# A change to a kernel

A Trainium2 kernel in raw Bass for eight cores. Each change is traced through the code before it is run; then its result is given, and at the end why.

## The inputs

From the reference program:

~~~python
kernel_name = 'mk_seq_preln_d1_jaxref_2048_3bf881'
def setup_inputs(seed: int = 0):
    np.random.seed(seed)
    _w = jnp.asarray
    def _L0_attn_setup():
        import jax, jax.numpy as jnp
        import numpy as np
        HIDDEN = 2048
        NUM_HEADS = 16
        HEAD_DIM = HIDDEN // NUM_HEADS
        RANK = 64
        BATCH = 1
        SEQ = 2048
        key = jax.random.key(seed)
        k1, k2, k3, k4, k5 = jax.random.split(key, 5)
        s_in = 0.02
        return {'hidden_states': jax.random.normal(k1, (BATCH, SEQ, HIDDEN), jnp.float32), 'Wq': jax.random.normal(k2, (RANK, HIDDEN), jnp.float32) * s_in, 'Wk': jax.random.normal(k3, (RANK, HIDDEN), jnp.float32) * s_in, 'Wv': jax.random.normal(k4, (HIDDEN, HIDDEN), jnp.float32) * s_in, 'Wo': jax.random.normal(k5, (HIDDEN, HIDDEN), jnp.float32) * s_in}
    _L0_attn_in = _L0_attn_setup()
    def _L0_ffn_setup():
        import jax, jax.numpy as jnp
        import numpy as np
        B, S, D, H = (4, 2048, 2048, 8192)
        def fwht(x):
            orig_shape = x.shape
            n = orig_shape[-1]
            x = x.reshape(-1, n)
            h = 1
            while h < n:
                xb = x.reshape(-1, n // (2 * h), 2, h)
                a = xb[:, :, 0, :]
                b = xb[:, :, 1, :]
                x = jnp.stack([a + b, a - b], axis=2).reshape(-1, n)
                h *= 2
            scale = jnp.asarray(1.0 / np.sqrt(n), dtype=x.dtype)
            return (x * scale).reshape(orig_shape)
        key = jax.random.key(seed)
        kx, k1, k2, k3 = jax.random.split(key, 4)
        x = jax.random.normal(kx, (B, S, D), dtype=jnp.float32)
        W1 = jax.random.normal(k1, (H, D), dtype=jnp.float32) * (1.0 / np.sqrt(D))
        W2 = jax.random.normal(k2, (D, H), dtype=jnp.float32) * (1.0 / np.sqrt(H))
        W3 = jax.random.normal(k3, (H, D), dtype=jnp.float32) * (1.0 / np.sqrt(D))
        return {'x': x, 'W1': W1, 'W2': W2, 'W3': W3}
    _L0_ffn_in = _L0_ffn_setup()
    _d = {
        "L0_attn_hidden_states": _L0_attn_in["hidden_states"],
        "L0_attn_Wq": _L0_attn_in["Wq"],
        "L0_attn_Wk": _L0_attn_in["Wk"],
        "L0_attn_Wv": _L0_attn_in["Wv"],
        "L0_attn_Wo": _L0_attn_in["Wo"],
        "L0_ffn_W1": _L0_ffn_in["W1"],
        "L0_ffn_W2": _L0_ffn_in["W2"],
        "L0_ffn_W3": _L0_ffn_in["W3"],
    }
    _x0 = _d["L0_attn_hidden_states"]
    _d["L0_attn_hidden_states"] = jax.random.normal(jax.random.fold_in(jax.random.key(seed), 1), (2, 4096, 2048), dtype=_x0.dtype)
    del _x0
    return _d
~~~

## The kernel

This version passes the check below.

~~~python
import numpy as np
import ml_dtypes
import concourse.bass as bass
import concourse.mybir as mybir
from concourse.bass_utils import run_bass_kernel_spmd
from contextlib import ExitStack
F32 = mybir.dt.float32
BF16 = mybir.dt.bfloat16
U8 = mybir.dt.uint8
AF = mybir.ActivationFunctionType
ALU = mybir.AluOpType
AX = mybir.AxisListType.X
D = 2048
S = 4096
HD = 8192
NJ = S // 128
NG = NJ // 4
OWN = 1024
NI = OWN // 128
NA = HD // 128
EPS = 1e-5
FWHT_SCALE = 1.0 / float(np.sqrt(HD))
KB = 1024
UNITS = [(0, 0), (1, 0), (0, 1), (1, 1)] + [(a, tt) for a in range(2, NA) for tt in range(2)]
UNIT_OF = {at: u for u, at in enumerate(UNITS)}
def build_program():
    nc = bass.Bass("TRN2", target_bir_lowering=False)
    xT = nc.dram_tensor("xT", [NJ, 128, D], F32, kind="ExternalInput").ap()
    wqkH = nc.dram_tensor("wqkH", [128, 16 * 128], F32, kind="ExternalInput").ap()
    wvH = nc.dram_tensor("wvH", [16, 128, 16 * 128], F32, kind="ExternalInput").ap()
    woH = nc.dram_tensor("woH", [4, 128, 4 * D], F32, kind="ExternalInput").ap()
    w1H = nc.dram_tensor("w1H", [NA, 128, 16 * 128], F32, kind="ExternalInput").ap()
    w3H = nc.dram_tensor("w3H", [NA, 128, 16 * 128], F32, kind="ExternalInput").ap()
    w2H = nc.dram_tensor("w2H", [64, 128, 4 * 512], F32, kind="ExternalInput").ap()
    h128_in = nc.dram_tensor("h128", [128, 128], BF16, kind="ExternalInput").ap()
    h64p_in = nc.dram_tensor("h64p", [128, 128], BF16, kind="ExternalInput").ap()
    idt_in = nc.dram_tensor("idt", [128, 128], BF16, kind="ExternalInput").ap()
    out = nc.dram_tensor("out", [OWN, D], F32, kind="ExternalOutput").ap()
    x2_dram = nc.dram_tensor("x2_scratch", [OWN, D], F32, kind="Internal").ap()
    es = ExitStack()
    with es:
        def sb(name, shape, dtype):
            return es.enter_context(nc.sbuf_tensor(name, shape, dtype))
        def sem(name):
            return es.enter_context(nc.semaphore(name))
        def sems(name, n):
            return [sem(f"{name}{i}") for i in range(n)]
        idt = sb("idt_t", [128, 128], BF16)
        h128 = sb("h128_t", [128, 128], BF16)
        h64p = sb("h64p_t", [128, 128], BF16)
        onesf = sb("onesf", [128, 1], F32)
        eps_t = sb("eps_t", [128, 1], F32)
        bn = [sb(f"bn{i}", [128, 4, 6], F32) for i in range(2)]
        mv = sb("mv", [128, NJ, 2], F32)
        lnv = sb("lnv", [128, NJ], F32)
        rstd = sb("rstd", [128, NJ], F32)
        nmr = sb("nmr", [128, NJ], F32)
        mx = sb("mx", [128, 8, NG], F32)
        m_col = sb("m_col", [128, 8], F32)
        m_bf = sb("m_bf", [128, 8], BF16)
        linv = sb("linv", [128, 8], F32)
        pacc = sb("pacc", [128, 512], F32)
        ar = sb("arena", [128, 202 * KB], U8)
        R0, R1, R2, R3 = 0, 128 * KB, 160 * KB, 192 * KB
        def carve(off, dtype, *shape):
            nb = int(np.prod(shape)) * mybir.dt.size(dtype)
            ap = ar[:, off:off + nb].bitcast(dtype)
            if len(shape) == 2:
                ap = ap.rearrange("p (c t) -> p c t", c=shape[0], t=shape[1])
            if len(shape) == 3:
                ap = ap.rearrange("p (b c t) -> p b c t", b=shape[0], c=shape[1], t=shape[2])
            return ap
        y_tok = carve(R0, BF16, 4, NJ, 512)
        wo_sb = carve(R0, BF16, 16, D)
        u_sb = carve(R0 + 64 * KB, BF16, 16, OWN)
        y2n = [carve(R0 + (96 + 4 * i) * KB, BF16, 16, 128) for i in range(2)]
        xb = [carve(R0 + (104 + 8 * i) * KB, F32, 4, 512) for i in range(3)]
        hp = carve(R0, BF16, 64, OWN)
        pt = carve(R1, BF16, NJ, 512)
        wqk = carve(R1, BF16, 16, 128)
        y2 = carve(R1, BF16, 16, OWN)
        yT = [carve(R2 + 16 * KB * i, BF16, 16, 512) for i in range(2)]
        z_sb = carve(R2, BF16, 16, OWN)
        w1_sb = [carve(R2 + 8 * KB * i, BF16, 16, 128) for i in range(4)]
        w3_sb = [carve(R2 + 8 * KB * i + 4 * KB, BF16, 16, 128) for i in range(4)]
        w2_sb = [carve(R2 + 4 * KB * i if i < 8 else R1 + 4 * KB * (i - 8), BF16, 4, 512)
                 for i in range(16)]
        kf = carve(R3, BF16, S)
        qf = carve(R3 + 8 * KB, BF16, OWN)
        wv_sb = [carve(R3, BF16, 16, 128), carve(R3 + 4 * KB, BF16, 16, 128),
                 carve(R0 + 96 * KB, BF16, 16, 128), carve(R0 + 100 * KB, BF16, 16, 128)]
        sg = [carve(R3 + KB * i, BF16, 512) for i in range(4)]
        h1s = [carve(R3 + 4 * KB + 2 * KB * i, BF16, OWN) for i in range(2)]
        x3 = [carve(R3 + 2 * KB * i, F32, 512) for i in range(4)]
        pair = [es.enter_context(nc.psum_tensor(f"pp{i}", [128, 1024], F32)) for i in range(4)]
        bank = [pair[i // 2][:, (i % 2) * 512:(i % 2 + 1) * 512] for i in range(8)]
        bank_t = [b.bitcast(BF16).rearrange("p (c t) -> p c t", c=8, t=128) for b in bank]
        bank_bf = [b.bitcast(BF16) for b in bank]
        s_cst = sem("s_cst")
        s_idt = sem("s_idt")
        s_wqk = sem("s_wqk")
        s_x = sems("s_xld", NJ)
        s_bn = sem("s_bn")
        s_mv = sem("s_mv")
        s_rs = sem("s_rs")
        s_nmr = sem("s_nmr")
        s_nmD = sem("s_nmD")
        s_nmA = sem("s_nmA")
        s_T = sem("s_T")
        s_Te = sem("s_Te")
        s_K = sem("s_K")
        s_kf = sem("s_kf")
        s_S = sem("s_S")
        s_rm = sem("s_rm")
        s_mb = sem("s_mb")
        s_tr = sem("s_tr")
        s_aug = sem("s_aug")
        s_ST = sem("s_ST")
        s_exp = sem("s_exp")
        s_ay = sem("s_ay")
        s_z = sem("s_z")
        s_lred = sem("s_lred")
        s_l = sem("s_l")
        s_linv = sem("s_linv")
        s_wv = sems("s_wv", 4)
        s_v = sem("s_v")
        s_u = sem("s_u")
        s_wo = sems("s_wo", 4)
        s_wom = sem("s_wom")
        s_xb = sems("s_xb", 3)
        s_x2 = sem("s_x2")
        s_bn2 = sem("s_bn2")
        s_mv2 = sem("s_mv2")
        s_rs2 = sem("s_rs2")
        s_y2n = sem("s_y2n")
        s_xst = sems("s_xst", 3)
        s_T2 = sem("s_T2")
        s_y2e = sem("s_y2e")
        s_w1 = sems("s_w1_", 4)
        s_w3 = sems("s_w3_", 4)
        s_g = sem("s_g")
        s_lm = sem("s_lm")
        s_silu = sem("s_silu")
        s_hid = sem("s_hid")
        s_h = sem("s_h")
        s_h1e = sem("s_h1e")
        s_sc = sems("s_sc", 2)
        s_h64 = sem("s_h64")
        s_h2e = sem("s_h2e")
        s_w2 = sems("s_w2_", 16)
        s_w2m = sem("s_w2m")
        s_dn = sem("s_dn")
        s_x2l = sems("s_x2l", 4)
        s_x3 = sem("s_x3")
        s_out = sems("s_out", 4)
        N_CST = 3
        def kf_count(g):
            return g + 1 + min(g + 1, 2)
        def pool_program(e):
            def load_x(jc):
                e.dma_start(out=y_tok[:, :, jc, :],
                            in_=xT[jc, :, :].rearrange("p (b t) -> p b t", b=4, t=512)).then_inc(s_x[jc], 16)
            for jc in range(4):
                load_x(jc)
            e.dma_start(out=wqk.rearrange("p c q -> p (c q)"), in_=wqkH[:, :]).then_inc(s_wqk, 16)
            for jc in range(4, NJ):
                load_x(jc)
            def load_wv(i):
                e.dma_start(out=wv_sb[i % 4].rearrange("p c q -> p (c q)"),
                            in_=wvH[i, :, :]).then_inc(s_wv[i % 4], 16)
            def load_wo(q):
                e.dma_start(out=wo_sb[:, 4 * q:4 * q + 4, :].rearrange("p c o -> p (c o)"),
                            in_=woH[q, :, :]).then_inc(s_wo[q], 16)
            e.wait_ge(s_ST, 32)
            load_wv(0)
            load_wv(1)
            e.wait_ge(s_ay, 20)
            load_wo(0)
            load_wo(1)
            e.wait_ge(s_ay, 24)
            load_wo(2)
            load_wo(3)
            e.wait_ge(s_ay, 32)
            load_wv(2)
            load_wv(3)
            for i in range(4, 16):
                e.wait_ge(s_v, i - 3)
                load_wv(i)
            for a in range(NA):
                if a == 0:
                    e.wait_ge(s_v, 16)
                if a >= 4:
                    e.wait_ge(s_g, UNIT_OF[a - 4, 1] + 1)
                e.dma_start(out=w1_sb[a % 4].rearrange("p c q -> p (c q)"),
                            in_=w1H[a, :, :]).then_inc(s_w1[a % 4], 16)
                if a >= 4:
                    e.wait_ge(s_lm, UNIT_OF[a - 4, 1] + 1)
                e.dma_start(out=w3_sb[a % 4].rearrange("p c q -> p (c q)"),
                            in_=w3H[a, :, :]).then_inc(s_w3[a % 4], 16)
            for q in range(64):
                if q < 8:
                    if q % 2 == 0:
                        e.wait_ge(s_g, UNIT_OF[60 + q // 2, 1] + 1)
                    else:
                        e.wait_ge(s_lm, UNIT_OF[60 + q // 2, 1] + 1)
                elif q < 16:
                    e.wait_ge(s_lm, 128)
                else:
                    ob, bq = divmod(q, 16)
                    e.wait_ge(s_w2m, (2 * ob - 1) * 16 + bq + 1)
                e.dma_start(out=w2_sb[q % 16].rearrange("p c o -> p (c o)"),
                            in_=w2H[q, :, :]).then_inc(s_w2[q % 16], 16)
        def sp_program(e):
            e.dma_start(out=idt[:, :], in_=idt_in[:, :]).then_inc(s_idt, 16)
            e.dma_start(out=h128[:, :], in_=h128_in[:, :]).then_inc(s_idt, 16)
            e.dma_start(out=h64p[:, :], in_=h64p_in[:, :]).then_inc(s_idt, 16)
            def load_xb(ic):
                e.dma_start(out=xb[ic % 3].rearrange("p b t -> p (b t)"),
                            in_=xT[ic, :, :]).then_inc(s_xb[ic % 3], 16)
            e.wait_ge(s_ay, 32)
            for ic in range(3):
                load_xb(ic)
            for ic in range(NI):
                e.wait_ge(s_x2, 4 * ic + 4)
                e.dma_start(out=x2_dram[ic * 128:(ic + 1) * 128, :],
                            in_=xb[ic % 3].rearrange("p b t -> p (b t)")).then_inc(s_xst[ic % 3], 16)
                if ic + 3 < NI:
                    e.wait_ge(s_xst[ic % 3], 16 * (ic // 3 + 1))
                    e.wait_ge(s_y2n, ic + 1)
                    load_xb(ic + 3)
            e.wait_ge(s_xst[0], 48)
            e.wait_ge(s_xst[1], 48)
            e.wait_ge(s_xst[2], 32)
            e.wait_ge(s_wom, 32)
            e.wait_ge(s_y2n, NI)
            e.wait_ge(s_T2, 2 * NI)
            for a in range(NA):
                e.wait_ge(s_h1e, UNIT_OF[a, 1] + 1)
                for s in range(2):
                    e.dma_start(out=hp[s * 64 + a:s * 64 + a + 1, :, :],
                                in_=h1s[a % 2][s * 64:(s + 1) * 64, :]).then_inc(s_sc[a % 2], 16)
            e.wait_ge(s_sc[0], 32 * 32)
            e.wait_ge(s_sc[1], 32 * 32)
            e.wait_ge(s_h, 128)
            for n in range(32):
                p, tc = divmod(n, 4)
                ob, tg = divmod(p, 2)
                tch = tg * 4 + tc
                if n >= 4:
                    e.wait_ge(s_out[n % 4], 16 * (n // 4))
                e.dma_start(out=x3[n % 4],
                            in_=x2_dram[tch * 128:(tch + 1) * 128,
                                        ob * 512:(ob + 1) * 512]).then_inc(s_x2l[n % 4], 16)
            for k in range(4):
                e.wait_ge(s_out[k], 16 * 8)
        def act_program(e):
            def rs(b):
                two = slice(2 * b, 2 * b + 2)
                e.wait_ge(s_mv, 2 * b + 2)
                e.activation(lnv[:, two], mv[:, two, 1], AF.Ln, bias=eps_t[:, :]).then_inc(s_rs, 1)
                e.wait_ge(s_rs, 2 * b + 1)
                e.activation(rstd[:, two], lnv[:, two], AF.Exp, scale=-0.5).then_inc(s_rs, 1)
            def norm_act(jc):
                e.wait_ge(s_nmr, jc // 2 + 1)
                yv = y_tok[:, :, jc, :]
                e.activation(yv, yv, AF.Identity, bias=nmr[:, jc:jc + 1],
                             scale=rstd[:, jc:jc + 1]).then_inc(s_nmA, 1)
            def t_evict(jc):
                g, j4 = divmod(jc, 4)
                if g >= 2 and j4 == 0:
                    e.wait_ge(s_K, g - 1)
                for h in range(2):
                    n = 2 * jc + h
                    e.wait_ge(s_T, n + 1)
                    e.copy(yT[g % 2][:, 8 * h:8 * h + 8, j4 * 128:(j4 + 1) * 128],
                           bank_t[n % 4]).then_inc(s_Te, 1)
            def kf_evict(g):
                e.wait_ge(s_K, g + 1)
                if g < 2:
                    e.copy(qf[0:64, g * 512:(g + 1) * 512], bank[4][0:64, :]).then_inc(s_kf, 1)
                e.copy(kf[0:64, g * 512:(g + 1) * 512], bank[4][64:128, :]).then_inc(s_kf, 1)
            e.wait_ge(s_cst, N_CST)
            for slot in range(2, NJ + 7):
                if slot % 2 == 0 and slot <= NJ:
                    rs((slot - 2) // 2)
                if slot % 2 == 1 and 3 <= slot < NJ:
                    norm_act(slot - 2)
                if 4 <= slot < NJ + 4:
                    t_evict(slot - 4)
                if slot % 4 == 2 and slot >= 10:
                    kf_evict((slot - 10) // 4)
            for hf in range(2):
                if hf == 1:
                    e.wait_ge(s_ay, 16)
                    e.wait_ge(s_lred, 8)
                for jp in range(16):
                    e.wait_ge(s_ST, 16 * hf + jp + 1)
                    e.activation(pt[:, 2 * jp:2 * jp + 2, :], pair[jp % 2][:, :],
                                 AF.Exp).then_inc(s_exp, 1)
                for dc in range(16):
                    e.wait_ge(s_ay, 16 * hf + dc + 1)
                    b = 4 + dc if dc < 4 else dc % 4
                    e.copy(z_sb[:, dc, hf * 512:(hf + 1) * 512], bank[b]).then_inc(s_z, 1)
            for i in range(16):
                e.wait_ge(s_v, i + 1)
                e.copy(u_sb[:, i, :], pair[i % 4][:, :]).then_inc(s_u, 1)
            def rs2(ic):
                e.wait_ge(s_mv2, ic + 1)
                e.activation(lnv[:, ic:ic + 1], mv[:, ic, 1:2], AF.Ln, bias=eps_t[:, :]).then_inc(s_rs2, 1)
                e.wait_ge(s_rs2, 2 * ic + 1)
                e.activation(rstd[:, ic:ic + 1], lnv[:, ic:ic + 1], AF.Exp, scale=-0.5).then_inc(s_rs2, 1)
            def y2_evict(ic):
                for h in range(2):
                    e.wait_ge(s_T2, 2 * ic + h + 1)
                    e.copy(y2[:, 8 * h:8 * h + 8, ic * 128:(ic + 1) * 128],
                           bank_t[6 + h]).then_inc(s_y2e, 1)
            rs2(0)
            for ic in range(1, NI):
                y2_evict(ic - 1)
                rs2(ic)
            def silu(u):
                e.wait_ge(s_g, u + 1)
                if u >= 4:
                    e.wait_ge(s_h, u - 3)
                e.activation(sg[u % 4], bank[u % 2], AF.Silu).then_inc(s_silu, 1)
            def h1_evict(u):
                a, tt = UNITS[u]
                e.wait_ge(s_h, u + 1)
                if a >= 2 and tt == 0:
                    e.wait_ge(s_sc[a % 2], 32 * (a // 2))
                e.copy(h1s[a % 2][:, tt * 512:(tt + 1) * 512], bank[4 + u % 2]).then_inc(s_h1e, 1)
            silu(0)
            y2_evict(NI - 1)
            for u in range(1, 128):
                silu(u)
                h1_evict(u - 1)
            h1_evict(127)
            for b in range(64):
                e.wait_ge(s_h64, b + 1)
                e.activation(hp[:, b, :], pair[2 + b % 2][:, :], AF.Copy,
                             scale=FWHT_SCALE).then_inc(s_h2e, 1)
            for n in range(32):
                p, tc = divmod(n, 4)
                ob, tg = divmod(p, 2)
                tch = tg * 4 + tc
                e.wait_ge(s_x3, n + 1)
                e.dma_start(out=out[tch * 128:(tch + 1) * 128, ob * 512:(ob + 1) * 512],
                            in_=x3[n % 4]).then_inc(s_out[n % 4], 16)
        def dve_program(e):
            e.memset(onesf[:, :], 1.0).then_inc(s_cst, 1)
            e.memset(eps_t[:, :], EPS).then_inc(s_cst, 1)
            e.memset(kf[64:65, :], 1.0).then_inc(s_cst, 1)
            def stats(jc):
                e.wait_ge(s_x[jc], 16)
                for b in range(4):
                    e.bn_stats(bn[jc % 2][:, b, :], y_tok[:, b, jc, :]).then_inc(s_bn, 1)
                e.wait_ge(s_bn, 4 * jc + 4)
                e.bn_aggr(mv[:, jc, :], bn[jc % 2][:, :, :]).then_inc(s_mv, 1)
            def norm(jc):
                e.wait_ge(s_rs, 2 * (jc // 2) + 2)
                yv = y_tok[:, :, jc, :]
                e.tensor_scalar(yv, yv, mv[:, jc, 0:1], rstd[:, jc:jc + 1],
                                ALU.subtract, ALU.mult).then_inc(s_nmD, 1)
            def neg_mean(jc):
                e.wait_ge(s_rs, 2 * (jc // 2) + 2)
                e.scalar_tensor_tensor(nmr[:, jc:jc + 1], mv[:, jc, 0:1], -1.0,
                                       rstd[:, jc:jc + 1], ALU.mult, ALU.mult).then_inc(s_nmr, 1)
            def row_max(n, ic, g, b):
                e.wait_ge(s_S, n + 1)
                e.reduce_max(mx[:, ic, g:g + 1], bank[b], axis=AX).then_inc(s_rm, 1)
            def max_row(hf, b):
                e.wait_ge(s_rm, 32 * hf + 32)
                e.reduce_max(m_col[:, 4 * hf:4 * hf + 4], mx[:, 4 * hf:4 * hf + 4, :],
                             axis=AX).then_inc(s_mb, 1)
                e.wait_ge(s_mb, 2 * hf + 1)
                e.tensor_copy(m_bf[:, 4 * hf:4 * hf + 4], m_col[:, 4 * hf:4 * hf + 4]).then_inc(s_mb, 1)
                e.wait_ge(s_tr, hf + 1)
                e.tensor_scalar_mul(qf[64:65, hf * 512:(hf + 1) * 512], bank_bf[b][0:1, 0:512],
                                    -1.0).then_inc(s_aug, 1)
            def l_reduce(hf, k):
                e.wait_ge(s_exp, 16 * hf + 16)
                if hf == 1:
                    e.wait_ge(s_l, 1)
                e.reduce_sum(pacc[:, 64 * k:64 * k + 64],
                             pt[:, :, 64 * k:64 * k + 64].rearrange("p j i -> p i j"),
                             axis=AX).then_inc(s_lred, 1)
            def l_inverse(hf):
                e.wait_ge(s_l, hf + 1)
                e.reciprocal(linv[:, 4 * hf:4 * hf + 4], bank[4][:, 0:4]).then_inc(s_linv, 1)
            for slot in range(NJ + 11):
                if slot < NJ:
                    stats(slot)
                if slot % 2 == 0 and 2 <= slot < NJ:
                    neg_mean(slot - 1)
                    norm(slot - 2)
                if slot == NJ:
                    norm(NJ - 2)
                    norm(NJ - 1)
                if slot >= 11:
                    g, ic = divmod(slot - 11, 4)
                    n = 4 * g + ic
                    row_max(n, ic, g, 5 + n % 3)
            max_row(0, 4)
            for k in range(8):
                for m in range(4 * k, 4 * k + 4):
                    row_max(32 + m, 4 + m // 8, m % 8, 4 + m % 4)
                l_reduce(0, k)
            max_row(1, 5)
            l_inverse(0)
            for k in range(8):
                l_reduce(1, k)
            l_inverse(1)
            def norm2(ic):
                e.wait_ge(s_rs2, 2 * ic + 2)
                if ic >= 2:
                    e.wait_ge(s_T2, 2 * (ic - 2) + 2)
                e.tensor_scalar(y2n[ic % 2].rearrange("p c t -> p (c t)"),
                                xb[ic % 3].rearrange("p b t -> p (b t)"),
                                mv[:, ic, 0:1], rstd[:, ic:ic + 1],
                                ALU.subtract, ALU.mult).then_inc(s_y2n, 1)
            e.wait_ge(s_v, 16)
            for ic in range(NI):
                e.wait_ge(s_xb[ic % 3], 16 * (ic // 3 + 1))
                for ob in range(4):
                    n = 4 * ic + ob
                    xv = xb[ic % 3][:, ob, :]
                    e.wait_ge(s_wom, n + 1)
                    if n == 0:
                        e.wait_ge(s_linv, 2)
                    e.scalar_tensor_tensor(xv, bank[n % 6], linv[:, ic:ic + 1], xv,
                                           ALU.mult, ALU.add).then_inc(s_x2, 1)
                    if ob == 0 and ic >= 1:
                        norm2(ic - 1)
                    e.wait_ge(s_x2, n + 1)
                    e.bn_stats(bn[ic % 2][:, ob, :], xv).then_inc(s_bn2, 1)
                e.wait_ge(s_bn2, 4 * ic + 4)
                e.bn_aggr(mv[:, ic, :], bn[ic % 2][:, :, :]).then_inc(s_mv2, 1)
            norm2(NI - 1)
            for u in range(128):
                e.wait_ge(s_silu, u + 1)
                e.wait_ge(s_lm, u + 1)
                e.tensor_tensor(sg[u % 4], sg[u % 4], bank[2 + u % 2], ALU.mult).then_inc(s_hid, 1)
            for n in range(32):
                p, tc = divmod(n, 4)
                e.wait_ge(s_dn, n + 1)
                e.wait_ge(s_x2l[n % 4], 16 * (n // 4 + 1))
                e.tensor_tensor(x3[n % 4], x3[n % 4], bank[4 * (p % 2) + tc], ALU.add).then_inc(s_x3, 1)
        def pe_program(e):
            def y_cols(jc, dc):
                return y_tok[:, dc // 4, jc, (dc % 4) * 128:(dc % 4 + 1) * 128]
            def transposes(jc):
                if jc % 2 == 0 or jc == NJ - 1:
                    e.wait_ge(s_nmD, (jc + 1) // 2 + 1)
                else:
                    e.wait_ge(s_nmA, jc // 2 + 1)
                for h in range(2):
                    n = 2 * jc + h
                    if n >= 4:
                        e.wait_ge(s_Te, n - 3)
                    for c in range(8):
                        mm = e.transpose(bank_t[n % 4][:, c, :], y_cols(jc, 8 * h + c), idt[:, :])
                    mm.then_inc(s_T, 1)
            def kq(g):
                if g == 0:
                    e.wait_ge(s_wqk, 16)
                else:
                    e.wait_ge(s_kf, kf_count(g - 1))
                e.wait_ge(s_Te, 8 * g + 8)
                for c in range(16):
                    mm = e.matmul(bank[4], wqk[:, c, :], yT[g % 2][:, c, :],
                                  start=(c == 0), stop=(c == 15))
                mm.then_inc(s_K, 1)
            def score(n, ii, j, b):
                e.matmul(bank[b], qf[0:64, ii * 128:(ii + 1) * 128], kf[0:64, j * 512:(j + 1) * 512],
                         start=True, stop=True).then_inc(s_S, 1)
            def score0(g, ic):
                n = 4 * g + ic
                if ic == 0:
                    e.wait_ge(s_kf, kf_count(g))
                if n >= 3:
                    e.wait_ge(s_rm, n - 2)
                score(n, ic, g, 5 + n % 3)
            def max_transpose(hf, b):
                e.wait_ge(s_mb, 2 * hf + 2)
                for ic in range(4):
                    mm = e.transpose(bank_bf[b][0:1, ic * 128:(ic + 1) * 128],
                                     m_bf[:, 4 * hf + ic:4 * hf + ic + 1], idt[:, :])
                mm.then_inc(s_tr, 1)
            def scores_t(hf, jp):
                if jp >= 2:
                    e.wait_ge(s_exp, 16 * hf + jp - 1)
                for h in range(2):
                    jc = 2 * jp + h
                    mm = e.matmul(bank[2 * (jp % 2) + h], kf[0:65, jc * 128:(jc + 1) * 128],
                                  qf[0:65, hf * 512:(hf + 1) * 512], start=True, stop=True)
                mm.then_inc(s_ST, 1)
            def l_matmul(hf):
                e.wait_ge(s_lred, 8 * hf + 8)
                for ic in range(4):
                    mm = e.matmul(bank[4][:, ic:ic + 1], pacc[:, ic * 128:(ic + 1) * 128], onesf[:, :],
                                  start=True, stop=True)
                mm.then_inc(s_l, 1)
            e.wait_ge(s_idt, 48)
            for jc in range(NJ):
                transposes(jc)
                if jc % 4 == 0 and jc >= 8:
                    score0(jc // 4 - 2, 0)
                    score0(jc // 4 - 2, 1)
                if jc % 4 == 1 and jc >= 8:
                    score0(jc // 4 - 2, 2)
                if jc % 4 == 1 and jc >= 4:
                    kq(jc // 4 - 1)
                if jc % 4 == 2 and jc >= 8:
                    score0(jc // 4 - 2, 3)
            for ic in range(3):
                score0(NG - 2, ic)
            kq(NG - 1)
            score0(NG - 2, 3)
            for ic in range(4):
                score0(NG - 1, ic)
            max_transpose(0, 4)
            for hf in range(2):
                e.wait_ge(s_aug, hf + 1)
                e.wait_ge(s_rm, 32 * hf + 32)
                if hf == 0:
                    e.wait_ge(s_Te, 64)
                else:
                    e.wait_ge(s_z, 14)
                scores_t(hf, 0)
                if hf == 1:
                    e.wait_ge(s_z, 16)
                    e.wait_ge(s_linv, 1)
                scores_t(hf, 1)
                for jp in range(16):
                    e.wait_ge(s_exp, 16 * hf + jp + 1)
                    for jc in (2 * jp, 2 * jp + 1):
                        for dc in range(4):
                            mm = e.matmul(bank[4 + dc], y_cols(jc, dc), pt[:, jc, :],
                                          start=(jc == 0), stop=(jc == NJ - 1))
                            if jc == NJ - 1:
                                mm.then_inc(s_ay, 1)
                    if jp + 2 < 16:
                        scores_t(hf, jp + 2)
                for dc in range(4, 16):
                    if dc >= 8:
                        e.wait_ge(s_z, 16 * hf + dc - 3)
                    for jc in range(NJ):
                        mm = e.matmul(bank[dc % 4], y_cols(jc, dc), pt[:, jc, :],
                                      start=(jc == 0), stop=(jc == NJ - 1))
                    mm.then_inc(s_ay, 1)
                    if hf == 0 and dc < 12:
                        for m in range(4 * (dc - 4), 4 * (dc - 4) + 4):
                            if m < 4:
                                e.wait_ge(s_z, m + 1)
                            else:
                                e.wait_ge(s_rm, 32 + m - 3)
                            score(32 + m, 4 + m // 8, m % 8, 4 + m % 4)
                    if hf == 0 and dc == 13:
                        e.wait_ge(s_rm, 64)
                        max_transpose(1, 5)
                    if dc == 13:
                        e.wait_ge(s_z, 16 * hf + 4)
                        l_matmul(hf)
            for i in range(16):
                e.wait_ge(s_wv[i % 4], 16 * (i // 4 + 1))
                if i == 2:
                    e.wait_ge(s_linv, 2)
                if i >= 4:
                    e.wait_ge(s_u, i - 3)
                for c in range(16):
                    if i == 0:
                        e.wait_ge(s_z, 16 + max(c + 1, 14))
                    if i == 1 and c == 0:
                        e.wait_ge(s_z, 32)
                    for hf in range(2):
                        mm = e.matmul(bank[2 * (i % 4) + hf], wv_sb[i % 4][:, c, :],
                                      z_sb[:, c, hf * 512:(hf + 1) * 512],
                                      start=(c == 0), stop=(c == 15))
                mm.then_inc(s_v, 1)
            def t2(ic):
                e.wait_ge(s_y2n, ic + 1)
                for h in range(2):
                    if ic >= 1:
                        e.wait_ge(s_y2e, 2 * (ic - 1) + h + 1)
                    for c in range(8):
                        mm = e.transpose(bank_t[6 + h][:, c, :], y2n[ic % 2][:, 8 * h + c, :], idt[:, :])
                    mm.then_inc(s_T2, 1)
            for ic in range(NI):
                for ob in range(4):
                    n = 4 * ic + ob
                    if n >= 6:
                        e.wait_ge(s_x2, n - 5)
                    for c in range(16):
                        if n == 0:
                            if c % 4 == 0:
                                e.wait_ge(s_wo[c // 4], 16)
                            e.wait_ge(s_u, max(c + 1, 13))
                        mm = e.matmul(bank[n % 6], u_sb[:, c, ic * 128:(ic + 1) * 128],
                                      wo_sb[:, c, ob * 512:(ob + 1) * 512],
                                      start=(c == 0), stop=(c == 15))
                    mm.then_inc(s_wom, 1)
                    if ob == 2 and ic >= 1:
                        t2(ic - 1)
            def had128(u):
                e.wait_ge(s_hid, u + 1)
                if u >= 2:
                    e.wait_ge(s_h1e, u - 1)
                e.matmul(bank[4 + u % 2], h128[:, :], sg[u % 4], start=True, stop=True).then_inc(s_h, 1)
            for u in range(128):
                a, tt = UNITS[u]
                e.wait_ge(s_w1[a % 4], 16 * (a // 4 + 1))
                e.wait_ge(s_y2e, 8 * tt + 8)
                if u < 2:
                    e.wait_ge(s_x2, 31 + u)
                else:
                    e.wait_ge(s_silu, u - 1)
                for c in range(16):
                    mm = e.matmul(bank[u % 2], w1_sb[a % 4][:, c, :], y2[:, c, tt * 512:(tt + 1) * 512],
                                  start=(c == 0), stop=(c == 15))
                mm.then_inc(s_g, 1)
                if u >= 1:
                    had128(u - 1)
                e.wait_ge(s_w3[a % 4], 16 * (a // 4 + 1))
                if u >= 2:
                    e.wait_ge(s_hid, u - 1)
                for c in range(16):
                    mm = e.matmul(bank[2 + u % 2], w3_sb[a % 4][:, c, :], y2[:, c, tt * 512:(tt + 1) * 512],
                                  start=(c == 0), stop=(c == 15))
                mm.then_inc(s_lm, 1)
                if u == 0:
                    t2(NI - 1)
            had128(127)
            def had64(b):
                if b >= 2:
                    e.wait_ge(s_h2e, b - 1)
                for h in range(2):
                    mm = e.matmul(bank[4 + 2 * (b % 2) + h], h64p[:, :], hp[:, b, h * 512:(h + 1) * 512],
                                  start=True, stop=True)
                mm.then_inc(s_h64, 1)
            e.wait_ge(s_sc[0], 32 * 32)
            e.wait_ge(s_sc[1], 32 * 32)
            e.wait_ge(s_silu, 128)
            e.wait_ge(s_hid, 128)
            e.wait_ge(s_h1e, 128)
            had64(0)
            had64(1)
            for p in range(8):
                ob, tg = divmod(p, 2)
                for b in range(64):
                    q = 16 * ob + b // 4
                    if b % 4 == 0:
                        e.wait_ge(s_w2[q % 16], 16 * (ob + 1))
                    if p == 0:
                        e.wait_ge(s_h2e, b + 1)
                    if p == 1 and b == 0:
                        e.wait_ge(s_h2e, 64)
                    for tc in range(4):
                        if p >= 2 and b == 0:
                            e.wait_ge(s_x3, 4 * (p - 2) + tc + 1)
                        mm = e.matmul(bank[4 * (p % 2) + tc],
                                      hp[:, b, (4 * tg + tc) * 128:(4 * tg + tc + 1) * 128],
                                      w2_sb[q % 16][:, b % 4, :], start=(b == 0), stop=(b == 63))
                        if b == 63:
                            mm.then_inc(s_dn, 1)
                    if b % 4 == 3 and b != 63:
                        mm.then_inc(s_w2m, 1)
                    if p == 0 and b + 2 < 64:
                        had64(b + 2)
        with nc.Block() as block:
            block.gpsimd(pool_program)
            block.sync(sp_program)
            block.scalar(act_program)
            block.vector(dve_program)
            block.tensor(pe_program)
    return nc
def _hadamard(n):
    h = np.array([[1.0]], dtype=np.float32)
    while h.shape[0] < n:
        h = np.block([[h, h], [h, -h]])
    return h
def prep_inputs(L0_attn_hidden_states, L0_attn_Wq, L0_attn_Wk, L0_attn_Wv,
                L0_attn_Wo, L0_ffn_W1, L0_ffn_W2, L0_ffn_W3):
    x = np.asarray(L0_attn_hidden_states)
    wqkT = np.concatenate([np.asarray(L0_attn_Wq), np.asarray(L0_attn_Wk)], axis=0).T
    wvT = np.asarray(L0_attn_Wv).T
    woT = np.asarray(L0_attn_Wo).T
    w1T = np.asarray(L0_ffn_W1).T
    w3T = np.asarray(L0_ffn_W3).T
    w2T = np.asarray(L0_ffn_W2).T
    base = {
        "wqkH": np.ascontiguousarray(
            wqkT.reshape(16, 128, 128).transpose(1, 0, 2).reshape(128, 16 * 128)),
        "wvH": np.ascontiguousarray(
            wvT.reshape(16, 128, 16, 128).transpose(2, 1, 0, 3).reshape(16, 128, 16 * 128)),
        "woH": np.ascontiguousarray(
            woT.reshape(4, 4, 128, D).transpose(0, 2, 1, 3).reshape(4, 128, 4 * D)),
        "w1H": np.ascontiguousarray(
            w1T.reshape(16, 128, NA, 128).transpose(2, 1, 0, 3).reshape(NA, 128, 16 * 128)),
        "w3H": np.ascontiguousarray(
            w3T.reshape(16, 128, NA, 128).transpose(2, 1, 0, 3).reshape(NA, 128, 16 * 128)),
        "w2H": np.ascontiguousarray(
            w2T.reshape(64, 2, 16, 4, 4, 512).transpose(4, 2, 1, 0, 3, 5).reshape(64, 128, 4 * 512)),
        "idt": np.eye(128, dtype=ml_dtypes.bfloat16),
        "h128": _hadamard(128).astype(ml_dtypes.bfloat16),
    }
    h64 = _hadamard(64)
    h64p = np.zeros((128, 128), dtype=np.float32)
    h64p[0:64, 0:64] = h64
    h64p[64:128, 64:128] = h64
    base["h64p"] = h64p.astype(ml_dtypes.bfloat16)
    in_maps = []
    for core in range(8):
        b, r = core // 4, core % 4
        m = dict(base)
        m["xT"] = np.ascontiguousarray(np.roll(x[b], -r * OWN, axis=0).reshape(NJ, 128, D))
        in_maps.append(m)
    return in_maps
def kernel(**inputs):
    in_maps = prep_inputs(**inputs)
    nc = build_program()
    res = run_bass_kernel_spmd(nc, in_maps, core_ids=list(range(8)))
    out = np.empty((2, S, D), dtype=np.float32)
    for core in range(8):
        b, r = core // 4, core % 4
        out[b, r * OWN:(r + 1) * OWN, :] = res.results[core]["out"]
    return out
~~~

## The check

Each version is built for the chip and then run in the instruction-level simulator with its race detector on. The run must end, and the outputs must be finite and agree with the reference within bounds. A version can fail by a data race, a semaphore race, a deadlock, NaN or inf, wrong values, a read of memory that it has not written, or a refusal by the build. The simulator fills memory that was never written with NaN and refuses most reads of bytes that still belong to an earlier tile.

## Change 1, to the kernel above

~~~diff
--- before.py
+++ after.py
@@ -78,6 +78,9 @@
         hp = carve(R0, BF16, 64, OWN)
         pt = carve(R1, BF16, NJ, 512)
         wqk = carve(R1, BF16, 16, 128)
+        wqk_f = carve(R1 + 4 * KB, F32, 16, 128)
+        avg = carve(R1 + 12 * KB, F32, 128)
+        kt = [carve(R1 + 13 * KB + KB * i, BF16, 4, 128) for i in range(2)]
         y2 = carve(R1, BF16, 16, OWN)
         yT = [carve(R2 + 16 * KB * i, BF16, 16, 512) for i in range(2)]
         z_sb = carve(R2, BF16, 16, OWN)
@@ -99,6 +102,8 @@
         s_cst = sem("s_cst")
         s_idt = sem("s_idt")
         s_wqk = sem("s_wqk")
+        s_wm = sem("s_wm")
+        s_wc = sem("s_wc")
         s_x = sems("s_xld", NJ)
         s_bn = sem("s_bn")
         s_mv = sem("s_mv")
@@ -109,6 +114,8 @@
         s_T = sem("s_T")
         s_Te = sem("s_Te")
         s_K = sem("s_K")
+        s_ks = sem("s_ks")
+        s_kT = sem("s_kT")
         s_kf = sem("s_kf")
         s_S = sem("s_S")
         s_rm = sem("s_rm")
@@ -153,17 +160,18 @@
         s_x2l = sems("s_x2l", 4)
         s_x3 = sem("s_x3")
         s_out = sems("s_out", 4)
-        N_CST = 3
+        N_CST = 4
+        def norm_on_act(jc):
+            return jc % 4 == 3 and jc < NJ - 1
+        def norm_rank(jc):
+            return sum(1 for k in range(jc + 1) if norm_on_act(k) == norm_on_act(jc))
         def kf_count(g):
             return g + 1 + min(g + 1, 2)
         def pool_program(e):
             def load_x(jc):
                 e.dma_start(out=y_tok[:, :, jc, :],
                             in_=xT[jc, :, :].rearrange("p (b t) -> p b t", b=4, t=512)).then_inc(s_x[jc], 16)
-            for jc in range(4):
-                load_x(jc)
-            e.dma_start(out=wqk.rearrange("p c q -> p (c q)"), in_=wqkH[:, :]).then_inc(s_wqk, 16)
-            for jc in range(4, NJ):
+            for jc in range(NJ):
                 load_x(jc)
             def load_wv(i):
                 e.dma_start(out=wv_sb[i % 4].rearrange("p c q -> p (c q)"),
@@ -211,6 +219,7 @@
                 e.dma_start(out=w2_sb[q % 16].rearrange("p c o -> p (c o)"),
                             in_=w2H[q, :, :]).then_inc(s_w2[q % 16], 16)
         def sp_program(e):
+            e.dma_start(out=wqk_f.rearrange("p c q -> p (c q)"), in_=wqkH[:, :]).then_inc(s_wqk, 16)
             e.dma_start(out=idt[:, :], in_=idt_in[:, :]).then_inc(s_idt, 16)
             e.dma_start(out=h128[:, :], in_=h128_in[:, :]).then_inc(s_idt, 16)
             e.dma_start(out=h64p[:, :], in_=h64p_in[:, :]).then_inc(s_idt, 16)
@@ -261,34 +270,50 @@
                 e.wait_ge(s_rs, 2 * b + 1)
                 e.activation(rstd[:, two], lnv[:, two], AF.Exp, scale=-0.5).then_inc(s_rs, 1)
             def norm_act(jc):
-                e.wait_ge(s_nmr, jc // 2 + 1)
+                e.wait_ge(s_nmr, jc // 4 + 1)
                 yv = y_tok[:, :, jc, :]
                 e.activation(yv, yv, AF.Identity, bias=nmr[:, jc:jc + 1],
                              scale=rstd[:, jc:jc + 1]).then_inc(s_nmA, 1)
             def t_evict(jc):
                 g, j4 = divmod(jc, 4)
                 if g >= 2 and j4 == 0:
-                    e.wait_ge(s_K, g - 1)
+                    e.wait_ge(s_K, 4 * (g - 1))
                 for h in range(2):
                     n = 2 * jc + h
                     e.wait_ge(s_T, n + 1)
                     e.copy(yT[g % 2][:, 8 * h:8 * h + 8, j4 * 128:(j4 + 1) * 128],
                            bank_t[n % 4]).then_inc(s_Te, 1)
+            def k_scale(jc):
+                g, j4 = divmod(jc, 4)
+                w = 128 if g < 2 else 64
+                e.wait_ge(s_rs, 2 * (jc // 2) + 2)
+                e.wait_ge(s_K, jc + 1)
+                if g >= 2 and j4 == 0:
+                    e.wait_ge(s_kT, g - 1)
+                e.activation(kt[g % 2][:, j4, 0:w], bank[4][:, j4 * 128:j4 * 128 + w], AF.Identity,
+                             scale=rstd[:, jc:jc + 1]).then_inc(s_ks, 1)
             def kf_evict(g):
-                e.wait_ge(s_K, g + 1)
+                e.wait_ge(s_kT, g + 1)
+                cols = slice(g * 512, (g + 1) * 512)
                 if g < 2:
-                    e.copy(qf[0:64, g * 512:(g + 1) * 512], bank[4][0:64, :]).then_inc(s_kf, 1)
-                e.copy(kf[0:64, g * 512:(g + 1) * 512], bank[4][64:128, :]).then_inc(s_kf, 1)
+                    e.copy(qf[0:64, cols], bank_bf[5][0:64, 0:512]).then_inc(s_kf, 1)
+                    e.copy(kf[0:64, cols], bank_bf[5][64:128, 0:512]).then_inc(s_kf, 1)
+                else:
+                    e.copy(kf[0:64, cols], bank_bf[5][0:64, 0:512]).then_inc(s_kf, 1)
             e.wait_ge(s_cst, N_CST)
-            for slot in range(2, NJ + 7):
+            for slot in range(1, NJ + 2):
+                if slot <= NJ:
+                    t_evict(slot - 1)
                 if slot % 2 == 0 and slot <= NJ:
                     rs((slot - 2) // 2)
-                if slot % 2 == 1 and 3 <= slot < NJ:
-                    norm_act(slot - 2)
-                if 4 <= slot < NJ + 4:
-                    t_evict(slot - 4)
-                if slot % 4 == 2 and slot >= 10:
-                    kf_evict((slot - 10) // 4)
+                if slot % 2 == 1 and 3 <= slot <= NJ + 1:
+                    k_scale(slot - 3)
+                    k_scale(slot - 2)
+                if slot % 4 == 3 and slot >= 7:
+                    kf_evict((slot - 7) // 4)
+                if slot % 4 == 2 and 6 <= slot <= NJ:
+                    norm_act(slot - 3)
+            kf_evict(NG - 1)
             for hf in range(2):
                 if hf == 1:
                     e.wait_ge(s_ay, 16)
@@ -349,7 +374,11 @@
         def dve_program(e):
             e.memset(onesf[:, :], 1.0).then_inc(s_cst, 1)
             e.memset(eps_t[:, :], EPS).then_inc(s_cst, 1)
+            e.memset(avg, 1.0 / D).then_inc(s_cst, 1)
             e.memset(kf[64:65, :], 1.0).then_inc(s_cst, 1)
+            e.wait_ge(s_wm, 1)
+            e.tensor_tensor(wqk, wqk_f, bank[7][:, 0:128].unsqueeze(1).broadcast_to([128, 16, 128]),
+                            ALU.subtract).then_inc(s_wc, 1)
             def stats(jc):
                 e.wait_ge(s_x[jc], 16)
                 for b in range(4):
@@ -358,6 +387,7 @@
                 e.bn_aggr(mv[:, jc, :], bn[jc % 2][:, :, :]).then_inc(s_mv, 1)
             def norm(jc):
                 e.wait_ge(s_rs, 2 * (jc // 2) + 2)
+                e.wait_ge(s_T, 2 * jc + 2)
                 yv = y_tok[:, :, jc, :]
                 e.tensor_scalar(yv, yv, mv[:, jc, 0:1], rstd[:, jc:jc + 1],
                                 ALU.subtract, ALU.mult).then_inc(s_nmD, 1)
@@ -387,20 +417,22 @@
             def l_inverse(hf):
                 e.wait_ge(s_l, hf + 1)
                 e.reciprocal(linv[:, 4 * hf:4 * hf + 4], bank[4][:, 0:4]).then_inc(s_linv, 1)
-            for slot in range(NJ + 11):
-                if slot < NJ:
-                    stats(slot)
-                if slot % 2 == 0 and 2 <= slot < NJ:
-                    neg_mean(slot - 1)
-                    norm(slot - 2)
-                if slot == NJ:
-                    norm(NJ - 2)
-                    norm(NJ - 1)
-                if slot >= 11:
-                    g, ic = divmod(slot - 11, 4)
-                    n = 4 * g + ic
-                    row_max(n, ic, g, 5 + n % 3)
+            def row_max0(n):
+                row_max(n, n % 4, n // 4, 6 + n % 2)
+            for slot in range(NJ):
+                stats(slot)
+                if slot % 4 == 1 and slot >= 5:
+                    neg_mean(slot - 2)
+                if slot >= 8:
+                    row_max0(slot - 8)
+            dve_norms = [jc for jc in range(NJ) if not norm_on_act(jc)]
+            norm(dve_norms[0])
+            norm(dve_norms[1])
+            for n in range(NJ - 8, NJ):
+                row_max0(n)
             max_row(0, 4)
+            for jc in dve_norms[2:]:
+                norm(jc)
             for k in range(8):
                 for m in range(4 * k, 4 * k + 4):
                     row_max(32 + m, 4 + m // 8, m % 8, 4 + m % 4)
@@ -449,10 +481,7 @@
             def y_cols(jc, dc):
                 return y_tok[:, dc // 4, jc, (dc % 4) * 128:(dc % 4 + 1) * 128]
             def transposes(jc):
-                if jc % 2 == 0 or jc == NJ - 1:
-                    e.wait_ge(s_nmD, (jc + 1) // 2 + 1)
-                else:
-                    e.wait_ge(s_nmA, jc // 2 + 1)
+                e.wait_ge(s_x[jc], 16)
                 for h in range(2):
                     n = 2 * jc + h
                     if n >= 4:
@@ -460,16 +489,33 @@
                     for c in range(8):
                         mm = e.transpose(bank_t[n % 4][:, c, :], y_cols(jc, 8 * h + c), idt[:, :])
                     mm.then_inc(s_T, 1)
-            def kq(g):
-                if g == 0:
-                    e.wait_ge(s_wqk, 16)
-                else:
-                    e.wait_ge(s_kf, kf_count(g - 1))
-                e.wait_ge(s_Te, 8 * g + 8)
+            def center_mean():
+                e.wait_ge(s_wqk, 16)
+                e.wait_ge(s_cst, N_CST)
                 for c in range(16):
-                    mm = e.matmul(bank[4], wqk[:, c, :], yT[g % 2][:, c, :],
+                    mm = e.matmul(bank[7][:, 0:128], avg, wqk_f[:, c, :], start=(c == 0), stop=(c == 15))
+                mm.then_inc(s_wm, 1)
+            def k_tok(jc):
+                g, j4 = divmod(jc, 4)
+                w = 128 if g < 2 else 64
+                if jc == 0:
+                    e.wait_ge(s_wc, 1)
+                e.wait_ge(s_Te, 2 * jc + 2)
+                if g >= 1 and j4 == 0:
+                    e.wait_ge(s_ks, 4 * g)
+                for c in range(16):
+                    mm = e.matmul(bank[4][:, j4 * 128:j4 * 128 + w],
+                                  yT[g % 2][:, c, j4 * 128:(j4 + 1) * 128], wqk[:, c, 128 - w:128],
                                   start=(c == 0), stop=(c == 15))
                 mm.then_inc(s_K, 1)
+            def k_transpose(g):
+                w = 128 if g < 2 else 64
+                e.wait_ge(s_ks, 4 * g + 4)
+                if g >= 1:
+                    e.wait_ge(s_kf, kf_count(g - 1))
+                for j4 in range(4):
+                    mm = e.transpose(bank_bf[5][0:w, j4 * 128:(j4 + 1) * 128], kt[g % 2][:, j4, 0:w], idt[:, :])
+                mm.then_inc(s_kT, 1)
             def score(n, ii, j, b):
                 e.matmul(bank[b], qf[0:64, ii * 128:(ii + 1) * 128], kf[0:64, j * 512:(j + 1) * 512],
                          start=True, stop=True).then_inc(s_S, 1)
@@ -477,9 +523,9 @@
                 n = 4 * g + ic
                 if ic == 0:
                     e.wait_ge(s_kf, kf_count(g))
-                if n >= 3:
-                    e.wait_ge(s_rm, n - 2)
-                score(n, ic, g, 5 + n % 3)
+                if n >= 2:
+                    e.wait_ge(s_rm, n - 1)
+                score(n, ic, g, 6 + n % 2)
             def max_transpose(hf, b):
                 e.wait_ge(s_mb, 2 * hf + 2)
                 for ic in range(4):
@@ -501,21 +547,29 @@
                                   start=True, stop=True)
                 mm.then_inc(s_l, 1)
             e.wait_ge(s_idt, 48)
-            for jc in range(NJ):
-                transposes(jc)
-                if jc % 4 == 0 and jc >= 8:
-                    score0(jc // 4 - 2, 0)
-                    score0(jc // 4 - 2, 1)
-                if jc % 4 == 1 and jc >= 8:
-                    score0(jc // 4 - 2, 2)
-                if jc % 4 == 1 and jc >= 4:
-                    kq(jc // 4 - 1)
-                if jc % 4 == 2 and jc >= 8:
-                    score0(jc // 4 - 2, 3)
-            for ic in range(3):
-                score0(NG - 2, ic)
-            kq(NG - 1)
+            center_mean()
+            for slot in range(NJ):
+                transposes(slot)
+                if slot >= 2:
+                    k_tok(slot - 2)
+                if slot % 4 == 2 and slot >= 6:
+                    k_transpose((slot - 6) // 4)
+                if slot >= 8:
+                    g, j4 = divmod(slot - 8, 4)
+                    if j4 == 0:
+                        score0(g, 0)
+                        score0(g, 1)
+                    if j4 == 1:
+                        score0(g, 2)
+                    if j4 == 2:
+                        score0(g, 3)
+            k_tok(NJ - 2)
+            score0(NG - 2, 0)
+            score0(NG - 2, 1)
+            k_tok(NJ - 1)
+            score0(NG - 2, 2)
             score0(NG - 2, 3)
+            k_transpose(NG - 1)
             for ic in range(4):
                 score0(NG - 1, ic)
             max_transpose(0, 4)
@@ -534,6 +588,8 @@
                 for jp in range(16):
                     e.wait_ge(s_exp, 16 * hf + jp + 1)
                     for jc in (2 * jp, 2 * jp + 1):
+                        if hf == 0:
+                            e.wait_ge(s_nmA if norm_on_act(jc) else s_nmD, norm_rank(jc))
                         for dc in range(4):
                             mm = e.matmul(bank[4 + dc], y_cols(jc, dc), pt[:, jc, :],
                                           start=(jc == 0), stop=(jc == NJ - 1))
~~~

### Trace

1. The hunks, in order.
   - Carves in R1: `wqk_f` (+4 KB, 8 KB long), `avg` (+12 KB, 512 B), `kt[0..1]` (+13 KB and +14 KB, 1 KB each).
   - New semaphores `s_wm`, `s_wc`, `s_ks`, `s_kT`. `N_CST` becomes 4. Helpers `norm_on_act` and `norm_rank` are added.
   - Pool drops the `wqk` load; SP loads `wqk_f`.
   - ACT: `norm_act` and `t_evict` get new counts, `k_scale` is new (bank 4 to `kt`), `kf_evict` reads bank 5, and the slot loop is new.
   - DVE: `avg` memset, centred `wqk` from bank 7, `norm` waits on `s_T`, new slot loop, late norms.
   - PE: raw transposes, `center_mean` (bank 7), `k_tok` (bank 4), `k_transpose` (bank 5), scores in banks 6 and 7, new slot loop, norm waits in the attention.

2. Do the carves overlap? `wqk` ends at +4 KB, `wqk_f` at +12 KB, `avg` at +12.5 KB, and `kt` spans +13 KB to +15 KB. All lie inside `pt` (32 KB). The first write to `pt` is the exp behind `e.wait_ge(s_ST, ...)`. That count comes from PE after every `k_tok` and `k_transpose`, and the Trainium skill (TensorE) states that matmuls complete in program order. DVE's read of `wqk_f` precedes `s_wc`, on which PE waited. No overlap is live.

3. Start-up. DVE increments `s_cst` four times, including `memset(avg, ...)`, before it waits on `s_wm`. PE waits for `s_idt` 48, `s_wqk` 16 and `s_cst` 4, then increments `s_wm`. DVE writes `wqk` and increments `s_wc`, and `k_tok(0)` waits on it. There is no cycle. The fp32 operands match those of `l_matmul`. The DVE instruction has one PSUM input and one SBUF input and writes bf16 SBUF, which is legal. The HWDGE load is fp32 to fp32, so no cast is involved. Bank 7 is next written by score n=1, after PE has waited on `s_wc`.

4. Is the mathematics the same? `avg` times `wqk_f`, accumulated over 16 chunks, gives each column's mean on every partition. x·(W − mean W) equals (x − mean x)·W, and `k_scale` multiplies by `rstd` per token. For g<2, w=128 gives q in rows 0–63 and k in 64–127 after the transpose. For g≥2, `wqk[:, c, 64:128]` gives k in rows 0–63. `kf_evict` agrees. Values hold.

5. In-place norms against raw readers. DVE `norm(jc)` waits on `s_T` 2jc+2. `norm_act(jc)` runs at ACT slot jc+3, after `t_evict(jc)` at slot jc+1 has waited for the same count. Statistics are read earlier through `s_mv`, `s_rs` and, for ACT, `s_nmr`. `neg_mean` runs at slots 5, 9, …, 29 for jc 3, 7, …, 27, seven in all. `norm_act` runs at slots 6, …, 30 for the same seven and waits for 1..7. DVE norms are 25, ascending, so `norm_rank` matches `s_nmD`. Closed.

6. Deadlock? ACT slot 3 runs `k_scale(1)`, needing `s_K` 2 from PE slot 3, which needs `s_Te` 4 from ACT slot 2. PE slot 6 runs `k_tok(4)` and `k_transpose(0)`, both needing `s_ks` 4 from ACT slot 5. ACT slot 7 runs `kf_evict(0)`, and PE slot 8 scores after `s_kf` 2.
   Middle trip: PE slot 12 score n=4 needs `s_kf` 4 (ACT slot 11) and `s_rm` 3 (DVE slot 10). DVE slot 13 `neg_mean(11)` needs `rs(5)`, ACT slot 12.
   Last trip: ACT slot 31 does `kf_evict(6)`; PE score n=24 needs `s_kf` 9 and `s_rm` 23. ACT slot 33 scales 30 and 31, PE transposes group 7 on `s_ks` 32, and `kf_evict(7)` follows. All ends.

7. Reuse of `yT`, `kt` and bank 5. `t_evict(8)` waits for `s_K` 4, so group 0's four tokens are read. `k_scale(8)` waits for `s_kT` 1, so `kt[0]` is free. `k_transpose(1)` waits for `s_kf` 2, so bank 5 is evicted. Scores wait `s_rm` n−1, so the row two back, in the same bank, is reduced. Closed.

8. Bank 4 within a group. PE writes `bank[4][:, j4 * 128:j4 * 128 + w]` for four tokens in turn, and ACT reads each token's columns in `k_scale`. The only wait that makes PE hold back for ACT's reads is:
   `if g >= 1 and j4 == 0: e.wait_ge(s_ks, 4 * g)`.
   Can `k_tok(2)` write bank 4 while `k_scale(1)` reads it? `k_scale(1)` needs `s_K` 2. `k_tok(2)` needs `s_Te` 6, which `t_evict(2)` supplies at ACT slot 3, ahead of `k_scale(0)` and `k_scale(1)` in the same slot. `transposes(4)` before it needs n=8 and 9: `s_Te` 5 and 6, again from `t_evict(2)`. Nothing between them waits on `s_ks`.
   The same holds between `k_tok(1)` and `k_scale(0)`, and for every j4 = 1, 2, 3 of every group.

9. Does the column split save it? The bytes are disjoint: columns 256–383 against 128–255. The partitions are all 128 on both sides, so all four quadrants are shared, and a bank is 2 KiB. The Trainium skill (PSUM) states that a TensorE write and a ScalarE read of one bank and quadrant collide even at disjoint columns, that the hardware does not arbitrate, and that semaphores must guard by bank and quadrant. `start=True` clearing the bank's bits leaves finished data in place, so no value is lost by accumulation alone. The conflict is of access.

10. Could timing keep them apart? After `t_evict(2)` ACT goes straight to two short activations, while PE may still have `k_tok(1)` in flight or run the 16 transposes of slot 4 before `k_tok(2)`. No semaphore decides it. Other banks in the change are exclusive: 0–3 by `s_Te`, 5 by `s_kf`, 6 and 7 by `s_rm`. At hf=0, bank 4 is free for `max_transpose(0, 4)` because PE has waited for `s_ks` 32.

11. The remaining operands: `kt` is bf16 into a bf16 PSUM transpose, with `idt` 128×128; `scale=rstd[:, jc:jc + 1]` is written by ACT and guarded by `s_rs`. Whether `unsqueeze` and `broadcast_to` exist on this access pattern is not shown, a small risk of a refusal.

12. Weighing. Values, counts and liveness hold. The one fault found is bank 4: PE writes of `k_tok` unordered with ACT reads of `k_scale` in the same bank and quadrants, first at tokens 0 to 2. The bytes are disjoint, so a detector that compared bytes only would let it pass; one that honours bank conflicts, which the check names, stops it. The forecast is a PSUM bank conflict, with a pass as the alternative.

Verdict before the run: it fails with a data race (chance of passing: 36 in 100).

### Result

The version failed with a data race.

~~~text
PsumBankConflict: PSUM bank conflict (core 0): Activation READ(pp2) and the earlier PE WRITE(pp2) both use PSUM bank 4, partitions 0-31, and nothing orders them: the earlier instruction is PE instruction #112 and engine Activation is only synchronized with PE instructions through #80.
Prior Instruction I-3536 :  PE Matmult out=[dt.float32@pp2_set+128:[[1024, 128], [1, 128]]] in=[dt.bfloat16@arena_set+67456:[[103424, 128], [1, 128]], dt.bfloat16@arena_set+89728:[[103424, 128], [1, 128]]] start_tensor_calc=False stop_tensor_calc=True tile_size=(128, 128) tile_position=(0, 0)  update:S[s_K]++1
Current Instruction I-818 : ACT Activation out=[dt.bfloat16@arena_set+72192:[[103424, 128], [1, 128]]] in=[dt.float32@pp2_set:[[1024, 128], [1, 128]], 0, dt.float32@rstd_set:[[32, 128], [1, 1]], 0] func=ActivationFunctionType.Identity  update:S[s_ks]++1
~~~

## Trying a fix

Step 8 found this for `k_tok(1)` and `k_scale(0)`: PE #80 ends `k_tok(0)`; #112 ends `k_tok(1)`, at `pp2_set+128`. With `s_ks` guarding only group starts, ACT must read after `s_K` reaches 4g+4, so its four scales must follow the group's last `t_evict`.

~~~diff
--- before.py
+++ after.py
@@ -288,5 +288,5 @@
                 w = 128 if g < 2 else 64
                 e.wait_ge(s_rs, 2 * (jc // 2) + 2)
-                e.wait_ge(s_K, jc + 1)
+                e.wait_ge(s_K, 4 * g + 4)
                 if g >= 2 and j4 == 0:
                     e.wait_ge(s_kT, g - 1)
@@ -307,7 +307,7 @@
                 if slot % 2 == 0 and slot <= NJ:
                     rs((slot - 2) // 2)
-                if slot % 2 == 1 and 3 <= slot <= NJ + 1:
-                    k_scale(slot - 3)
-                    k_scale(slot - 2)
+                if slot % 4 == 1 and slot >= 5:
+                    for jc in range(slot - 5, slot - 1):
+                        k_scale(jc)
                 if slot % 4 == 3 and slot >= 7:
                     kf_evict((slot - 7) // 4)
~~~

All four writes of a group precede its reads, and `s_ks` 4g keeps the next group's writes behind them. The risk is deadlock: ACT slot 5 needs `s_K` 4 from PE slot 5, which needs only `s_Te` 8 from ACT slot 4. PE slot 6 then finds `s_ks` 4. Slot 33 scales tokens 28 to 31 before `kf_evict(7)`. Counts close; a later fault hidden by this early stop remains possible. Chance of passing: 86 in 100.

The patched version passed the check.

The run confirms that the two hunks together pass the check; neither was run alone, nor was the patched version run on a chip. The patch cures the fault but gives up `k_scale` reads between the `k_tok` writes of one group. "guarding only group starts" is false: `k_transpose(g)` also waits for `s_ks` 4g+4. "needs only `s_Te` 8" is false: PE slot 5 also waits for `s_x[5]` 16.

## Why change 1 failed

Deciding rule (the message and the Trainium skill's PSUM page): two engines must be ordered per bank and quadrant, even at disjoint columns. Before the change, `kq(g)` filled bank 4, `kf_evict(g)` waited for `s_K` g+1, and the next `kq` waited for `s_kf`. A chip would be harmed when the accesses overlap: the skill gives PSUM_COLLISION and mostly wrong data for the reader.

The trace in hindsight. Step 8 decided it, with step 9 supplying the bank rule. Step 8 centres on `k_tok(2)` against `k_scale(1)` and names the reported pair in one sentence; the cause is the same.

Two statements are false. Step 8: "The only wait that makes PE hold back for ACT's reads". `k_transpose` also holds PE with `e.wait_ge(s_ks, 4 * g + 4)`, as step 6 itself counts; it comes after the last `k_tok` of its group, so it orders no `k_tok` write against an earlier token's `k_scale` read of the same group.

Step 12: bank conflicts, "which the check names". The text of the check lists a data race and does not mention bank conflicts; only the message shows that a bank conflict is reported.

Step 12's doubt about a detector that compares bytes is settled: it reports bank and partitions. Step 11's doubt about `unsqueeze` and `broadcast_to` is settled too: the program was built and ran. The patched version passed with both calls in place.

To carry over. When a change splits one PSUM bank into column slices that PE fills while ScalarE or VectorE drains earlier slices, check that waits in both directions order every write and read of that bank and quadrant, since disjoint columns do not separate them.
